# A change to a kernel

A Trainium2 kernel in raw Bass. Each change is traced through the code before it is run; then its result is given, and at the end why.

## The inputs

The reference program's inputs, by name, type and shape:

~~~text
x: float32 [4, 384, 64, 64]
L0_conv_ln_w: float32 [384]
L0_conv_ln_b: float32 [384]
L0_conv_in_proj_w: float32 [1536, 384]
L0_conv_conv_w: float32 [768, 1, 4]
L0_conv_conv_b: float32 [768]
L0_conv_x_proj_w: float32 [56, 768]
L0_conv_dt_w: float32 [768, 24]
L0_conv_dt_b: float32 [768]
L0_conv_A_log: float32 [768, 16]
L0_conv_D: float32 [768]
L0_conv_out_proj_w: float32 [384, 768]
L1_conv_qkv_w: float32 [1152, 384]
L1_conv_proj_w: float32 [384, 384]
L1_conv_proj_b: float32 [384]
~~~

## The kernel

This version passes the check below. Parts that the changes do not touch are left out, as marked.

~~~python
from contextlib import ExitStack
import numpy as np
import concourse.bass as bass
from concourse import mybir
F32 = mybir.dt.float32
ALU = mybir.AluOpType
ACT = mybir.ActivationFunctionType
AX = mybir.AxisListType
P = 128
NBATCH, DIM, L = 4, 384, 4096
NJ = DIM // P
CH = 512
CPB = L // CH
NCH = NBATCH * CPB
DIN = 2 * DIM
ND = DIN // P
NS = 16
RANK = DIM // 16
NT = CH // P
HALO = 3
GROUP_PARTS = 4
HEADS, HD, WIN = 8, DIM // 8, 64
HP = 64
NU = HEADS // 2
BY_POOL = (2, 5, 8, 11)
BY_DVE = tuple(n for n in range(NS) if n not in BY_POOL)
# ... lines 27 to 32 stand in the diff
def build(nc, x, ln_w, ln_b, w_in, conv_w, conv_b, w_x, w_dt, dt_b, a_log, d_skip, w_out,
          w_q, w_k, w_v, w_p, proj_b, out):
    xc_d = nc.dram_tensor("xc_spill", (NCH + 1, P, ND, CH), F32).ap()
    z_d = nc.dram_tensor("z_spill", (NCH + 1, P, ND, CH), F32).ap()
    bc_d = nc.dram_tensor("bc_spill", (NCH + 1, 2 * NS, CH), F32).ap()
    x1_d = nc.dram_tensor("x1", (NCH + 1, P, NJ, CH), F32).ap()
    with ExitStack() as ctx:
        ident = ctx.enter_context(nc.sbuf_tensor("ident", [P, P], F32))
        quarter = ctx.enter_context(nc.sbuf_tensor("quarter", [P, P], F32))
        mean_w = ctx.enter_context(nc.sbuf_tensor("mean_w", [P, P], F32))
        eps_col = ctx.enter_context(nc.sbuf_tensor("eps_col", [P, 1], F32))
        stats = ctx.enter_context(nc.sbuf_tensor("stats", [P, (NCH + 1) * NJ * 6], F32))
        gsc = ctx.enter_context(nc.sbuf_tensor("gsc", [P, NCH], F32))
        gbi = ctx.enter_context(nc.sbuf_tensor("gbi", [P, NCH], F32))
        input_statistics(nc, x, ident, quarter, mean_w, eps_col, stats)
        group_affine(nc, "in", stats, quarter, eps_col, gsc, gbi)
        scan_layer(nc, x, ln_w, ln_b, w_in, conv_w, conv_b, w_x, w_dt, dt_b, a_log, d_skip, w_out,
                   xc_d, z_d, bc_d, x1_d, ident, mean_w, eps_col, stats, gsc, gbi)
        group_affine(nc, "mid", stats, quarter, eps_col, gsc, gbi)
        attention_layer(nc, x1_d, w_q, w_k, w_v, w_p, proj_b, out, ident, gsc, gbi)
def input_statistics(nc, x, ident, quarter, mean_w, eps_col, stats):
    RX = 4
    with ExitStack() as ctx:
# ... lines 56 to 61 left out
        def _(sp):
            with sp.Fori(0, NCH // RX) as g:
# ... lines 64 to 67 left out
        def _(dve):
            dve.sem_inc(done, RX * NJ)
            nc.vector.memset(stats[:, 0:NJ * 6], 0.0)
            nc.vector.memset(eps_col[:], 1e-5)
            nc.vector.memset(mean_w[:], 1.0 / DIM)
            with dve.Fori(0, NCH // RX) as g:
                for r in range(RX):
                    dve.wait_ge(loaded[r], g * 16 + 16)
                    for j in range(NJ):
                        at = (g * RX + (r + 1)) * (NJ * 6) + j * 6
                        nc.vector.bn_stats(stats[:, bass.ds(at, 6)], xt[:, r, j, :]).then_inc(done, 1)
# ... lines 79 to 94 left out
def group_affine(nc, tag, stats, quarter, eps_col, gsc, gbi):
    with ExitStack() as ctx:
# ... lines 97 to 109 left out
        def _(dve):
            per = CPB * NJ * 6
            for b in range(NBATCH):
                s = stats[:, NJ * 6 + b * per:NJ * 6 + (b + 1) * per]
# ... lines 114 to 117 left out
            nc.vector.tensor_tensor(dev[:], mv[:, :, 0], pm[:, 0:NBATCH], ALU.subtract).then_inc(dv, 1)
            dve.wait_ge(dv, 6)
            nc.vector.tensor_tensor(sq[:], dev[:], dev[:], ALU.mult).then_inc(dv, 1)
            dve.wait_ge(dv, 7)
            nc.vector.tensor_tensor(sq[:], sq[:], mv[:, :, 1], ALU.add).then_inc(dv, 1)
            dve.wait_ge(ac, 2)
            nc.vector.scalar_tensor_tensor(out=bi[:], in0=pm[:, 0:NBATCH], scalar=-1.0, in1=rs[:],
                                           op0=ALU.mult, op1=ALU.mult).then_inc(dv, 1)
# ... lines 126 to 137 left out
        def _(act):
# ... lines 139 to 142 left out
            nc.scalar.activation(rs[:], rs[:], ACT.Exp, scale=-0.5).then_inc(ac, 1)
            act.wait_ge(ac, 2)
def scan_layer(nc, x, ln_w, ln_b, w_in, conv_w, conv_b, w_x, w_dt, dt_b, a_log, d_skip, w_out,
               xc_d, z_d, bc_d, x1_d, ident, mean_w, eps_col, stats, gsc, gbi):
    with ExitStack() as ctx:
        def sb(name, shape):
            return ctx.enter_context(nc.sbuf_tensor(name, shape, F32))
        def sem(name):
            return ctx.enter_context(nc.semaphore(name))
# ... lines 152 to 155 left out
        cw = sb("cw", [P, ND, HALO + 1])
        cb = sb("cb", [P, ND])
        dtb = sb("dtb", [P, ND])
        dsk = sb("dsk", [P, ND])
        neg_a = sb("neg_a", [P, ND, NS])
        lnw = sb("lnw", [P, NJ])
        lnb = sb("lnb", [P, NJ])
        in_b = sb("in_b", [P, 2 * ND])
        xs = sb("xs", [P, NJ, CH])
        xn = sb("xn", [P, NJ, CH])
        xb = sb("xb", [P, 2, HALO + CH])
        halo = sb("halo", [P, ND, HALO])
# ... lines 168 to 173 stand in the diff
        sp_w = sb("sp_w", [P, CH])
        sp_r = sb("sp_r", [P, CH])
        dt = sb("dt", [P, 2, CH])
        u = sb("u", [P, 2, CH])
        xj = sb("xj", [P, 2, CH])
        zj = sb("zj", [P, 2, CH])
        dx = sb("dx", [P, CH])
        bb = sb("bb", [P, NS, CH])
        cc = sb("cc", [P, NS, CH])
        dbx = sb("dbx", [P, RH, CH])
        h = sb("h", [P, RH, CH])
        hc = sb("hc", [P, RC, CH])
        state = sb("state", [P, ND, NS])
        yt_s = sb("yt_s", [P, CH])
        yg = sb("yg", [P, ND, CH])
        def bank(name):
            return ctx.enter_context(nc.psum_tensor(name, [P, 512], F32))
# ... lines 191 to 194 left out
        p_g = [bank("p_g0"), bank("p_g1")]
# ... lines 196 to 201 left out
        s_hcv = sem("hc_dve")
        s_hcg = sem("hc_pool")
        s_hcf = sem("hc_used")
# ... lines 205 to 216 left out
        s_res = sem("residual_done")
        s_stat = sem("stats_done")
        s_lna = sem("ln_act")
        s_lnm = sem("ln_mm")
        s_lnd = sem("ln_dve")
        s_im = sem("in_mm")
        s_iev = sem("in_copied")
        s_cv = sem("conv_done")
        s_si = sem("silu_done")
        s_xm = sem("x_mm")
        s_xd = sem("xd_done")
        s_rl = sem("residual_loaded")
        s_xl = sem("x_loaded")
        s_os = sem("x1_stored")
        s_xcs = [sem(f"xc_stored{k}") for k in range(3)]
        s_zs = [sem(f"z_stored{k}") for k in range(3)]
        s_bcs = sem("bc_stored")
        s_bl = [sem(f"b_loaded{q}") for q in range(4)]
        s_cl = [sem(f"c_loaded{q}") for q in range(4)]
        s_xjl = [sem("xj_loaded0"), sem("xj_loaded1")]
# ... lines 237 to 242 stand in the diff
                with eng.Fori(0, CPB - 1) as c:
                    body(b * CPB + c, "chunk", b)
                body(b * CPB + (CPB - 1), "last", b)
        @block.sync
        def _(sp):
            for dst, src in ((win, w_in), (wx, w_x), (wdt, w_dt), (wout, w_out), (cw, conv_w), (cb, conv_b),
                             (dtb, dt_b), (dsk, d_skip), (neg_a, a_log), (lnw, ln_w), (lnb, ln_b)):
                sp.dma_start(dst[:], src).then_inc(s_w, 16)
# ... lines 251 to 257 stand in the diff
                sp.dma_start(xc_d[q, :, 2 * k:2 * k + 2, :], xc[:, 2 * k:2 * k + 2, :]).then_inc(s_xcs[k], 16)
                sp.dma_start(z_d[q, :, 2 * k:2 * k + 2, :], zt[:]).then_inc(s_zs[k], 16)
            def store_bc(q):
                sp.wait_ge(s_xd, q + 1)
                sp.dma_start(bc_d[q], xd[32:64, :]).then_inc(s_bcs, 16)
            def load_b(q, k):
                src = bc_d[q, 4 * k:4 * k + 4, :].rearrange("(o n) t -> o n t", o=1).to_broadcast([P, 4, CH])
                sp.dma_start(bb[:, 4 * k:4 * k + 4, :], src).then_inc(s_bl[k], 16)
            def load_c(q, k):
                src = bc_d[q, NS + 4 * k:NS + 4 * k + 4, :].rearrange("(o n) t -> o n t", o=1).to_broadcast([P, 4, CH])
                sp.dma_start(cc[:, 4 * k:4 * k + 4, :], src).then_inc(s_cl[k], 16)
            def load_tile(i, d):
                m, r = i * ND + d, d % 2
                if not isinstance(m, int):
                    sp.compute_val(i * 16 + 16)
                    sp.compute_val(m + C_ONE)
                sp.wait_ge(s_gate, m + C_ONE)
                if d % 2 == 0:
                    sp.wait_ge(s_xcs[d // 2], i * 16 + 16)
# ... lines 277 to 283 stand in the diff
            sp.wait_ge(s_bcs, 16)
            for k in range(4):
                load_b(0, k)
                load_c(0, k)
            load_tile(0, 0)
            def body(i, kind, b):
                if kind == "image":
# ... lines 291 to 304 stand in the diff
                        store_bc(q)
                        load_tile(q, 0)
                        sp.wait_ge(s_bcs, q * 16 + 16)
                        for k in range(4):
                            e = i * (ND * NS) + 5 * NS + 4 * k + 4
                            sp.wait_ge(s_dbx, e + C_DBX)
                            load_b(q, k)
                            v = i * (ND * NDV) + 5 * NDV + sum(n < 4 * k + 4 for n in BY_DVE) + C_HCV
                            g = i * (ND * NPL) + 5 * NPL + sum(n < 4 * k + 4 for n in BY_POOL)
                            sp.compute_val(v)
                            sp.compute_val(g)
                            sp.wait_ge(s_hcv, v)
# ... lines 317 to 326 stand in the diff
            sp.wait_ge(s_xjl[0], (NCH * 3 + 1) * 16)
            sp.wait_ge(s_zjl[0], (NCH * 3 + 1) * 16 + C_ONE)
        @block.scalar
        def _(act):
            act.sem_inc(s_exp, C_EXP)
            act.sem_inc(s_jit, C_JIT)
            act.sem_inc(s_yts, C_ONE)
            act.preload_act_table_set(EXP_LN)
            act.wait_ge(s_w, 16 * 11)
            nc.scalar.activation(neg_a[:], neg_a[:], ACT.Exp).then_inc(s_prepa, 1)
            act.wait_ge(s_prepm, 1)
            nc.scalar.activation(in_b[:], p_dt[:, 0:2 * ND], ACT.Copy).then_inc(s_prepa, 1)
            act.wait_ge(s_prepa, 2)
            act.wait_ge(s_prep, 8)
            def scale(q, j):
                if j == 0:
                    act.wait_ge(s_xl, q * 16 + 16)
                    act.wait_ge(s_prep, 8)
                at = bass.ds(q % NCH, 1)
                nc.scalar.activation(xs[:, j, :], xs[:, j, :], ACT.Identity, scale=gsc[:, at],
# ... lines 347 to 373 stand in the diff
                    act.wait_ge(s_cv, q * 36 + 6 * t + 5)
                    nc.scalar.activation(xc[:, t, :], xc[:, t, :], ACT.Silu, bias=cb[:, t:t + 1]).then_inc(s_si, 1)
                act.wait_ge(s_iev, q * 12 + 4 * k + 4)
                nc.scalar.activation(zt[:], zt[:], ACT.Silu).then_inc(s_si, 1)
                act.preload_act_table_set(EXP_LN)
            def copy_xd(q):
                act.wait_ge(s_xm, q + 1)
                act.wait_ge(s_bcs, q * 16)
                act.wait_ge(s_dtm, q * ND)
                nc.scalar.activation(xd[:], p_g[1][0:64, :], ACT.Copy).then_inc(s_xd, 1)
            def softplus(i, d, step):
# ... lines 385 to 389 left out
                elif step == 1:
                    act.wait_ge(s_jit, m * 6 + 1 + C_JIT)
                    nc.scalar.activation(sp_e[:], sp_e[:], ACT.Exp, scale=-1.0).then_inc(s_jit, 1)
                elif step == 2:
                    nc.scalar.activation(sp_r[:], p_dt[:], ACT.Relu, bias=dtb[:, d:d + 1]).then_inc(s_jit, 1)
                elif step == 3:
                    act.wait_ge(s_xjl[r], (i * 3 + d // 2 + 1) * 16)
                    act.wait_ge(s_dxu, m)
                    nc.scalar.activation(dx[:], xj[:, r, :], ACT.Copy, scale=dsk[:, d:d + 1]).then_inc(s_jit, 1)
                elif step == 4:
                    act.wait_ge(s_dt, m * 4 + 1)
                    nc.scalar.activation(sp_l[:], sp_w[:], ACT.Ln).then_inc(s_jit, 1)
                else:
                    act.wait_ge(s_re, m + 1)
                    nc.scalar.activation(sp_e[:], sp_e[:], ACT.Square, scale=0.5 ** 0.5).then_inc(s_jit, 1)
            def copy_y(i, d):
                m = i * ND + d
                act.wait_ge(s_hcf, m * NS + C_HCF)
                act.wait_ge(s_yb, m + C_ONE)
                nc.scalar.activation(yt_s[:], p_yt[(d + 1) % 2][:], ACT.Copy).then_inc(s_yts, 1)
            def prepare(q):
                for j in range(NJ):
                    scale(q, j)
                for j in range(NJ):
                    square(q, j)
                ln_rstd(q)
                exp_rstd(q)
                for k in range(12):
                    copy_in(q, k)
                    if k % 4 == 3:
                        silu(q, k // 4)
                copy_xd(q)
            prepare(0)
            for s in range(6):
                softplus(0, 0, s)
            def body(i, kind, b):
                if kind == "image":
                    return
                q = i + 1
                for d in range(ND):
                    m = i * ND + d
                    for n in range(NS):
                        if n == 0:
                            act.wait_ge(s_dt, m * 4 + 4)
# ... lines 434 to 461 stand in the diff
        def _(dve):
            dve.sem_inc(s_scan, C_SCAN)
            dve.sem_inc(s_hcv, C_HCV)
            dve.sem_inc(s_res, C_RES)
            dve.sem_inc(s_gate, C_ONE)
            dve.sem_inc(s_state, C_ONE)
            nc.vector.memset(p_yt[1][:], 0.0).then_inc(s_prep, 1)
            nc.vector.memset(zj[:, 1, :], 0.0).then_inc(s_prep, 1)
            nc.vector.memset(yg[:], 0.0).then_inc(s_prep, 1)
            nc.vector.memset(halo[:], 0.0).then_inc(s_prep, 1)
            dve.wait_ge(s_w, 16 * 11)
            dve.wait_ge(s_prepa, 1)
            nc.vector.tensor_scalar(neg_a[:], neg_a[:], -1.0, None, ALU.mult).then_inc(s_prep, 1)
            dve.wait_ge(s_prepm, 1)
            for j in range(NJ):
                nc.vector.tensor_scalar(win[:, j, :], win[:, j, :], lnw[:, j:j + 1], None, ALU.mult)\
                    .then_inc(s_prep, 1)
            dve.wait_ge(s_prep, 8)
# ... lines 480 to 491 stand in the diff
                if step == 0:
# ... lines 493 to 499 stand in the diff
                    if t % 2 == 0:
                        dve.wait_ge(s_xcs[t // 2], q * 16)
                    nc.vector.tensor_scalar(xc[:, t, :], xb[:, r, 0:CH], cw[:, t, 0:1], None, ALU.mult)\
                        .then_inc(s_cv, 1)
                elif step < 5:
                    dve.wait_ge(s_cv, base + step)
                    nc.vector.scalar_tensor_tensor(out=xc[:, t, :], in0=xb[:, r, step - 1:step - 1 + CH],
                                                   scalar=cw[:, t, step - 1:step], in1=xc[:, t, :],
                                                   op0=ALU.mult, op1=ALU.add).then_inc(s_cv, 1)
                else:
                    nc.vector.tensor_copy(halo[:, t, :], xb[:, r, CH:CH + HALO]).then_inc(s_cv, 1)
            def clear_halo(q, b):
                dve.wait_ge(s_cv, q * 36)
                nc.vector.memset(halo[:], 0.0).then_inc(s_prep, 1)
                dve.wait_ge(s_prep, b * 2 + 10)
            def softplus(i, d, step):
                m = i * ND + d
                if step == 0:
                    dve.wait_ge(s_jit, m * 6 + 2 + C_JIT)
                    nc.vector.tensor_scalar(sp_w[:], sp_e[:], 1.0, None, ALU.add).then_inc(s_dt, 1)
                elif step == 1:
                    dve.wait_ge(s_jit, m * 6 + 5 + C_JIT)
                    nc.vector.scalar_tensor_tensor(out=sp_w[:], in0=sp_w[:], scalar=1.0, in1=sp_l[:],
                                                   op0=ALU.subtract, op1=ALU.subtract).then_inc(s_dt, 1)
                elif step == 2:
# ... lines 525 to 528 left out
                else:
                    dve.wait_ge(s_dt, m * 4 + 3)
                    dve.wait_ge(s_exp, m * NS)
                    dve.wait_ge(s_u, m)
                    nc.vector.tensor_tensor(dt[:, d % 2, :], sp_r[:], sp_w[:], ALU.subtract).then_inc(s_dt, 1)
            def gate(i, d):
                m, e, r = i * ND + d, (d - 1) % ND, (d + 1) % 2
                dve.wait_ge(s_yb, m + 1 + C_ONE)
                if d > 0:
                    dve.wait_ge(s_zjl[r], (i * 3 + e // 2 + 1) * 16 + C_ONE)
                else:
                    dve.wait_ge(s_zjl[r], i * (3 * 16) + C_ONE)
                if d == 1:
                    dve.wait_ge(s_om, i * NJ + NJ)
                nc.vector.tensor_tensor(yg[:, e, :], zj[:, r, :], p_yb[:], ALU.mult).then_inc(s_gate, 1)
            def residual(i, j):
# ... lines 545 to 555 stand in the diff
                dve.wait_ge(s_dbx, e + 1 + C_DBX)
                if (n - RH) % NS in BY_DVE:
                    back = BY_DVE.index((n - RH) % NS) + 1 - (NDV if n < RH else 0)
                    dve.wait_ge(s_hcv, m * NDV + back + C_HCV)
                else:
                    dve.wait_ge(s_hcg, m * NPL + BY_POOL.index(n - RH) + 1)
                dve.wait_ge(s_state, m * 4 + n // 4 + C_ONE)
                nc.vector.tensor_tensor_scan(h[:, n % RH, :], p_da[n % 2][:], dbx[:, n % RH, :],
                                             state[:, d, n:n + 1], ALU.mult, ALU.add).then_inc(s_scan, 1)
            def times_c(i, d, n):
                e = (i * ND + d) * NS + n
                dve.wait_ge(s_scan, e + 1 + C_SCAN)
                dve.wait_ge(s_hcf, e + 1)
                if n % 4 == 0 and d == 0:
                    dve.wait_ge(s_cl[n // 4], i * 16 + 16)
                nc.vector.tensor_tensor(hc[:, n % RC, :], h[:, n % RH, :], cc[:, n, :], ALU.mult).then_inc(s_hcv, 1)
            def keep_state(i, d, k):
                dve.wait_ge(s_scan, (i * ND + d) * NS + 4 * k + 4 + C_SCAN)
                nc.vector.tensor_copy(state[:, d, 4 * k:4 * k + 4], h[:, :, CH - 1]).then_inc(s_state, 1)
            def prepare(q):
                for j in range(NJ):
                    centre(q, j)
                for j in range(NJ):
                    normalise(q, j)
                for t in range(ND):
                    for s in range(6):
                        conv(q, t, s)
            prepare(0)
            for s in range(4):
                softplus(0, 0, s)
            def body(i, kind, b):
                if kind == "image":
                    dve.wait_ge(s_state, i * (ND * 4) + C_ONE)
                    dve.wait_ge(s_scan, i * (ND * NS) + C_SCAN)
                    nc.vector.memset(state[:], 0.0).then_inc(s_prep, 1)
                    return
                dve.wait_ge(s_prep, b * 2 + 9)
                q = i + 1
                for d in range(ND):
                    for n in range(NS):
                        scan(i, d, n)
                        if n and n - 1 in BY_DVE:
# ... lines 598 to 623 stand in the diff
            for j in range(NJ):
                residual(NCH, j)
                statistics(NCH, j)
        @block.gpsimd
        def _(pool):
            pool.sem_inc(s_dbx, C_DBX)
            pool.sem_inc(s_u, C_U)
            def relu_e(i, d):
                m = i * ND + d
                pool.wait_ge(s_jit, m * 6 + 3 + C_JIT)
                nc.gpsimd.tensor_tensor(sp_r[:], sp_r[:], sp_e[:], ALU.add).then_inc(s_re, 1)
            def dt_x(i, d):
# ... lines 636 to 638 left out
                pool.wait_ge(s_dbx, m * NS)
                nc.gpsimd.tensor_tensor(u[:, r, :], dt[:, r, :], xj[:, r, :], ALU.mult).then_inc(s_u, 1)
            def times_b(i, d, n):
# ... lines 642 to 646 left out
                pool.wait_ge(s_scan, m * NS + n + 1)
                nc.gpsimd.tensor_tensor(dbx[:, n % RH, :], u[:, d % 2, :], bb[:, n, :], ALU.mult)\
                    .then_inc(s_dbx, 1)
            def times_c(i, d, n):
                e = (i * ND + d) * NS + n
# ... lines 652 to 655 left out
                nc.gpsimd.tensor_tensor(hc[:, n % RC, :], h[:, n % RH, :], cc[:, n, :], ALU.mult)\
# ... lines 657 to 659 left out
            def body(i, kind, b):
                if kind == "image":
                    return
                for d in range(ND):
                    for n in range(NS):
# ... lines 665 to 677 left out
        @block.tensor
        def _(pe):
            pe.sem_inc(s_hcf, C_HCF)
            pe.sem_inc(s_yb, C_ONE)
            pe.wait_ge(s_w, 16 * 11)
            for t in range(2 * ND):
                for j in range(NJ):
                    last = nc.tensor.matmul(p_dt[:, t:t + 1], win[:, j, t * P:(t + 1) * P], lnb[:, j:j + 1],
                                            start=j == 0, stop=j == NJ - 1)
            last.then_inc(s_prepm, 1)
            pe.wait_ge(s_prepa, 2)
# ... lines 689 to 695 stand in the diff
            def variance(q):
# ... lines 697 to 706 stand in the diff
                    pe.wait_ge(s_lna, q * 8 + 7)
                else:
                    pe.wait_ge(s_iev, q * 12 + k - 1)
                for j in range(NJ):
                    last = nc.tensor.matmul(p_g[(k + 1) % 2][:], win[:, j, t * P:(t + 1) * P], xn[:, j, :],
                                            start=j == 0, stop=j == NJ - 1)
                last.then_inc(s_im, 1)
            def project_x(q):
                pe.wait_ge(s_si, q * 9 + 8)
                pe.wait_ge(s_iev, q * 12 + 11)
                for t in range(ND):
                    last = nc.tensor.matmul(p_g[1][0:64, :], wx[:, t, :], xc[:, t, :], start=t == 0, stop=t == ND - 1)
                last.then_inc(s_xm, 1)
            def project_dt(i, d):
                m = i * ND + d
                if d == 0:
                    pe.wait_ge(s_xd, i + 1)
# ... lines 724 to 733 stand in the diff
                    pe.wait_ge(s_res, i * NJ + 1 + C_RES)
                for t in range(ND):
                    last = nc.tensor.matmul(p_g[j % 2][:], wout[:, t, j, :], yg[:, t, :],
                                            start=t == 0, stop=t == ND - 1)
                last.then_inc(s_om, 1)
            def add_skip(i, d):
                m = i * ND + d
                pe.wait_ge(s_jit, m * 6 + 4 + C_JIT)
                pe.wait_ge(s_yts, m + C_ONE)
                for b in range(NT):
                    last = nc.tensor.matmul(p_yt[d % 2][:, b * P:(b + 1) * P], dx[:, b * P:(b + 1) * P], ident[:],
                                            start=b == 0, stop=False, is_transpose=True, skip_group_check=True)
                last.then_inc(s_dxu, 1)
            def add_state(i, d, n):
                m = i * ND + d
                if n in BY_DVE:
                    pe.wait_ge(s_hcv, m * NDV + BY_DVE.index(n) + 1 + C_HCV)
                else:
                    pe.wait_ge(s_hcg, m * NPL + BY_POOL.index(n) + 1)
                for b in range(NT):
                    last = nc.tensor.matmul(p_yt[d % 2][:, b * P:(b + 1) * P], hc[:, n % RC, b * P:(b + 1) * P],
                                            ident[:], start=False, stop=n == NS - 1, is_transpose=True,
                                            skip_group_check=True)
                last.then_inc(s_hcf, 1)
            def turn_back(i, d):
# ... lines 759 to 761 left out
                for b in range(NT):
                    last = nc.tensor.matmul(p_yb[:, b * P:(b + 1) * P], yt_s[:, b * P:(b + 1) * P], ident[:],
                                            start=True, stop=True, is_transpose=True)
                last.then_inc(s_yb, 1)
            def prepare(q):
                mean(q)
                variance(q)
                for k in range(12):
                    project_in(q, k)
                project_x(q)
            prepare(0)
            project_dt(0, 0)
            def body(i, kind, b):
                if kind == "image":
                    return
                q = i + 1
# ... lines 778 to 794 stand in the diff
                                project_dt(i, d + 1)
                            else:
                                project_dt(q, 0)
                        add_state(i, d, n)
# ... lines 799 to 805 stand in the diff
            return ctx.enter_context(nc.sbuf_tensor(name, shape, F32))
        def sem(name):
            return ctx.enter_context(nc.semaphore(name))
        def bank(name, shape=(P, 512)):
            return ctx.enter_context(nc.psum_tensor(name, list(shape), F32))
        wq = sb("wq", [P, NJ, NU, P])
        wk = sb("wk", [P, NJ, NU, P])
        wv = sb("wv", [P, NJ, DIM])
        wp = sb("wp", [P, NU, NJ, P])
        pb = sb("pb", [P, NJ])
        x1s = sb("x1s", [P, 2, NJ, CH])
        xn = sb("axn", [P, 2, NJ, CH])
# ... lines 818 to 833 left out
        s_xl = [sem("a_x0"), sem("a_x1")]
        s_os = [sem("a_out0"), sem("a_out1")]
# ... lines 836 to 851 left out
        def pairs(eng, body):
            with eng.Fori(0, NCH // 2) as half:
# ... lines 854 to 856 left out
        def _(sp):
            for dst, src in ((wq, w_q), (wk, w_k), (wv, w_v), (wp, w_p), (pb, proj_b)):
                sp.dma_start(dst[:], src).then_inc(s_w, 16)
            for s in s_os:
                sp.sem_inc(s, C_ATT)
            sp.dma_start(x1s[:, 0], x1[1]).then_inc(s_xl[0], 16)
            def body(g, half, r):
                if r == 0:
                    sp.wait_ge(s_os[1], half * 16 + C_ATT)
                else:
                    sp.wait_ge(s_os[0], half * 16 + 16 + C_ATT)
                sp.dma_start(x1s[:, 1 - r], x1[(g + 1) % NCH + 1]).then_inc(s_xl[1 - r], 16)
                sp.wait_ge(s_pd, g * NJ + NJ + C_ATT)
                sp.dma_start(out[g], x1s[:, r]).then_inc(s_os[r], 16)
            pairs(sp, body)
            sp.wait_ge(s_os[0], NCH // 2 * 16 + C_ATT)
            sp.wait_ge(s_os[1], NCH // 2 * 16 + C_ATT)
            sp.wait_ge(s_xl[0], (NCH // 2 + 1) * 16)
        @block.scalar
        def _(act):
            act.sem_inc(s_ptc, C_ATT)
            def scale(g, r, loads):
                act.wait_ge(s_xl[r], loads)
                act.wait_ge(s_vm, g * NT - NT + C_ATT)
                act.wait_ge(s_zero, 1)
                at = bass.ds(g % NCH, 1)
                for j in range(NJ):
                    nc.scalar.activation(xn[:, r, j, :], x1s[:, r, j, :], ACT.Identity, scale=gsc[:, at],
                                         bias=gbi[:, at]).then_inc(s_xn, 1)
# ... lines 886 to 898 left out
            def exps(g, s):
                w = g * NT + s
                act.wait_ge(s_dv, w * 7 + 4 + C_ATT)
                nc.scalar.activation(pr[:, s % 2], pr[:, s % 2], ACT.Exp, scale=HD ** -0.5).then_inc(s_ex, 1)
# ... lines 903 to 908 left out
            scale(0, 0, 16)
            for k in range(8):
                copy_qk(0, 0, k)
            def body(g, half, r):
                scale(g + 1, 1 - r, half * 16 + (16 if r == 0 else 32))
# ... lines 914 to 923 left out
        def _(dve):
# ... lines 925 to 935 left out
            def maxima(g, s):
# ... lines 937 to 941 left out
                for a in range(2):
# ... lines 943 to 945 left out
                    nc.vector.tensor_tensor(pr[:, r, :, a, :], v, m, ALU.subtract).then_inc(s_dv, 1)
            def normalise(g, s):
                w, r = g * NT + s, s % 2
                dve.wait_ge(s_ex, w + 1)
                nc.vector.tensor_reduce(sm[:, r], pr[:, r], AX.X, ALU.add).then_inc(s_dv, 1)
                dve.wait_ge(s_dv, w * 7 + 5 + C_ATT)
                nc.vector.reciprocal(ri[:, r], sm[:, r]).then_inc(s_dv, 1)
                dve.wait_ge(s_dv, w * 7 + 6 + C_ATT)
                flat = pr[:, r].rearrange("p u a k -> p (u a) k")
                inv = ri[:, r].rearrange("p u (a o) -> p (u a) o", o=1).to_broadcast([P, HEADS, WIN])
                nc.vector.tensor_tensor(flat, flat, inv, ALU.mult).then_inc(s_dv, 1)
# ... lines 957 to 963 left out
            def add(g, r, j):
                dve.wait_ge(s_pm, g * NJ + j + 1 + C_ATT)
                nc.vector.scalar_tensor_tensor(out=x1s[:, r, j, :], in0=p_d[j % 2][:], scalar=pb[:, j:j + 1],
                                               in1=x1s[:, r, j, :], op0=ALU.add, op1=ALU.add).then_inc(s_pd, 1)
            def body(g, half, r):
                for s in range(NT):
# ... lines 970 to 973 left out
                    normalise(g, s)
                copy_o(g, r, NT - 1)
                for j in range(NJ):
                    add(g, r, j)
            pairs(dve, body)
        @block.tensor
        def _(pe):
# ... lines 981 to 984 left out
            def project_qk(g, r, k):
# ... lines 986 to 992 left out
                for j in range(NJ):
                    last = nc.tensor.matmul(p_d[k % 2][:], w[:, j, k % NU, :], xn[:, r, j, :],
                                            start=j == 0, stop=j == NJ - 1)
                last.then_inc(s_qk, 1)
            def values(g, r, s):
                w = g * NT + s
                pe.wait_ge(s_vcd, w * 2 + C_ATT)
                for j in range(NJ):
                    last = nc.tensor.matmul(p_v[:, 0:DIM], xn[:, r, j, s * P:(s + 1) * P], wv[:, j, :],
                                            start=j == 0, stop=j == NJ - 1)
                last.then_inc(s_vm, 1)
            def scores(g, r, s):
# ... lines 1005 to 1011 left out
                for a in range(2):
                    for uu in range(NU):
                        for c in range(2):
                            at = slice(s * P + c * WIN, s * P + (c + 1) * WIN)
                            last = nc.tensor.matmul(
# ... lines 1017 to 1019 left out
                last.then_inc(s_sm, 1)
            def turn(g, s):
# ... lines 1022 to 1024 left out
                for uu in range(NU):
                    last = nc.tensor.matmul(p_t[:, uu * P:(uu + 1) * P],
                                            pr[:, s % 2, uu].rearrange("p a k -> p (a k)"), ident[:],
                                            start=True, stop=True, is_transpose=True)
                last.then_inc(s_pt, 1)
            def weigh(g, s):
# ... lines 1031 to 1036 left out
                for a in range(2):
                    for uu in range(NU):
                        for c in range(2):
                            at = slice(uu * P + c * WIN, uu * P + (c + 1) * WIN)
                            last = nc.tensor.matmul(
                                p_o[a][64 * a:64 * a + 64, at], vs[64 * a:64 * a + 64, s % 2, c, uu, :],
                                pt[64 * a:64 * a + 64, uu, c * WIN:(c + 1) * WIN], start=True, stop=True)
                last.then_inc(s_om, 1)
            def project(g, r, j):
# ... lines 1046 to 1051 left out
                for uu in range(NU):
                    last = nc.tensor.matmul(p_d[j % 2][:], wp[:, uu, j, :], ot[:, r, uu, :],
                                            start=uu == 0, stop=uu == NU - 1)
                last.then_inc(s_pm, 1)
# ... lines 1056 to 1071 left out
def kernel(**inputs):
# ... lines 1073 to 1083 left out
    x = a["x"].reshape(NBATCH, P, NJ, CPB, CH).transpose(0, 3, 1, 2, 4).reshape(NCH, P, NJ, CH)
# ... lines 1085 to 1090 left out
    laid = {
# ... lines 1092 to 1095 left out
        "conv_w": tiles(a["conv_w"].reshape(DIN, HALO + 1)),
# ... lines 1097 to 1111 left out
    for name, v in laid.items():
        v = np.ascontiguousarray(v)
        arrays[f"in_{name}"] = v
        args[name] = nc.dram_tensor(f"in_{name}", v.shape, mybir.dt.from_np(v.dtype), kind="ExternalInput").ap()
    out = nc.dram_tensor("out_0", (NCH, P, NJ, CH), F32, kind="ExternalOutput").ap()
# ... lines 1117 to 1120 left out
~~~

## The check

Each version is built for the chip and then run in the instruction-level simulator with its race detector on. The run must end, and the outputs must be finite and agree with the reference within bounds. A version can fail by a data race, a semaphore race, a deadlock, NaN or inf, wrong values, a read of memory that it has not written, or a refusal by the build. The simulator fills memory that was never written with NaN and refuses most reads of bytes that still belong to an earlier tile.

## Change 1, to the kernel above

~~~diff
--- before.py
+++ after.py
@@ -27,6 +27,10 @@
 NDV, NPL = len(BY_DVE), len(BY_POOL)
 RH = 4
 RC = 8
+MEAN_AT, CENTRE_AT, OUT_AT, VAR_AT, NORM_AT = 5, 7, 7, NS + 4, NS + 9
+IN_AT, IN_STEP = 2 * NS - 4, 3
+CONV_AT = IN_AT + 4
+X_AT = IN_AT + 12 * IN_STEP + 7
 EXP_LN = "natural_log_exp_and_others"
 C_SCAN, C_HCV, C_HCF, C_DBX, C_EXP, C_U, C_RES, C_JIT, C_ONE = 4, 4, RC, NS, NS, 1, NJ, 6, 1
 C_ATT = 8
@@ -168,6 +172,7 @@
         xc = sb("xc", [P, ND, CH])
         zt = sb("zt", [P, 2, CH])
         rstd = zt[:, 0, :]
+        squares = [zt[:, 0, :], zt[:, 1, :], xb[:, 0, 0:CH]]
         xd = sb("xd", [64, CH])
         sp_e = sb("sp_e", [P, CH])
         sp_l = sb("sp_l", [P, CH])
@@ -237,6 +242,8 @@
         s_zjl = [sem("zj_loaded0"), sem("zj_loaded1")]
         block = ctx.enter_context(nc.Block())
         N_LOADS = 12
+        def in_tile(k):
+            return 2 * (k // 4) + k % 2, k % 4 >= 2
         def chunks(eng, body):
             with eng.Fori(0, NBATCH) as b:
                 body(b * CPB, "image", b)
@@ -251,7 +258,7 @@
             for s in s_zjl:
                 sp.sem_inc(s, C_ONE)
             def load_x(q, at):
-                sp.wait_ge(s_os, q * 16)
+                sp.wait_ge(s_lnd, q * 6)
                 sp.dma_start(xs[:], x[at]).then_inc(s_xl, 16)
             def store_silu(q, k):
                 sp.wait_ge(s_si, q * 9 + 3 * k + 3)
@@ -277,7 +284,8 @@
                     sp.wait_ge(s_zs[d // 2], i * 16 + 16)
                 sp.dma_start(xj[:, r, :], xc_d[i, :, d, :]).then_inc(s_xjl[r], 16)
                 sp.dma_start(zj[:, r, :], z_d[i, :, d, :]).then_inc(s_zjl[r], 16)
-            load_x(0, 0)
+            sp.dma_start(xs[:], x[0]).then_inc(s_xl, 16)
+            load_x(1, 1)
             for k in range(3):
                 store_silu(0, k)
             store_bc(0)
@@ -291,14 +299,16 @@
                     return
                 q = i + 1
                 for d in range(ND):
+                    if d == 0:
+                        sp.wait_ge(s_im, i * 12 + 12)
+                        sp.dma_start(xn[:], x[(i + (NCH - 1)) % NCH]).then_inc(s_rl, 16)
+                    if d == 1:
+                        sp.wait_ge(s_stat, i * NJ + NJ)
+                        sp.dma_start(x1_d[i], xn[:]).then_inc(s_os, 16)
+                    if d == 2:
+                        load_x(q + 1, (q + 1) % NCH)
                     if d < ND - 1:
                         load_tile(i, d + 1)
-                    if d == 0:
-                        sp.wait_ge(s_lnm, i * 2 + 2)
-                        sp.dma_start(xs[:], x[(i + (NCH - 1)) % NCH]).then_inc(s_rl, 16)
-                        sp.wait_ge(s_stat, i * NJ + NJ)
-                        sp.dma_start(x1_d[i], xs[:]).then_inc(s_os, 16)
-                        load_x(q, q % NCH)
                     if 2 <= d < 5:
                         store_silu(q, d - 2)
                     if d == 5:
@@ -317,10 +327,11 @@
                             sp.wait_ge(s_hcg, g)
                             load_c(q, k)
             chunks(sp, body)
-            sp.wait_ge(s_lnm, NCH * 2 + 2)
-            sp.dma_start(xs[:], x[NCH - 1]).then_inc(s_rl, 16)
+            sp.wait_ge(s_im, NCH * 12 + 12)
+            sp.dma_start(xn[:], x[NCH - 1]).then_inc(s_rl, 16)
             sp.wait_ge(s_stat, NCH * NJ + NJ)
-            sp.dma_start(x1_d[NCH], xs[:]).then_inc(s_os, 16)
+            sp.dma_start(x1_d[NCH], xn[:]).then_inc(s_os, 16)
+            sp.wait_ge(s_xl, (NCH + 2) * 16)
             sp.wait_ge(s_os, (NCH + 1) * 16)
             for s in s_xcs + s_zs + s_bl + s_cl:
                 sp.wait_ge(s, (NCH + 1) * 16)
@@ -347,27 +358,29 @@
                                      bias=gbi[:, at]).then_inc(s_lna, 1)
             def square(q, j):
                 act.wait_ge(s_lnd, q * 6 + j + 1)
-                nc.scalar.activation(xs[:, j, :], xn[:, j, :], ACT.Square).then_inc(s_lna, 1)
+                if j == 0:
+                    act.wait_ge(s_zs[2], q * 16)
+                    act.wait_ge(s_cv, q * 36)
+                nc.scalar.activation(squares[j], xs[:, j, :], ACT.Square).then_inc(s_lna, 1)
             def ln_rstd(q):
                 act.wait_ge(s_lnm, q * 2 + 2)
-                act.wait_ge(s_zs[2], q * 16)
                 nc.scalar.activation(rstd, p_g[0][:], ACT.Ln, bias=eps_col[:, 0:1]).then_inc(s_lna, 1)
             def exp_rstd(q):
                 act.wait_ge(s_lna, q * 8 + 7)
                 nc.scalar.activation(rstd, rstd, ACT.Exp, scale=-0.5).then_inc(s_lna, 1)
             def copy_in(q, k):
-                t = k // 2
+                t, is_z = in_tile(k)
                 act.wait_ge(s_im, q * 12 + k + 1)
-                if k % 2 == 0:
+                if not is_z:
                     act.wait_ge(s_cv, q * 36 + 6 * (t - 1) if t >= 2 else q * 36 + 0)
-                    nc.scalar.activation(xb[:, t % 2, HALO:], p_g[1][:], ACT.Identity,
+                    nc.scalar.activation(xb[:, t % 2, HALO:], p_g[(k + 1) % 2][:], ACT.Identity,
                                          bias=in_b[:, t:t + 1]).then_inc(s_iev, 1)
                 else:
                     if t == 0:
                         act.wait_ge(s_lnd, q * 6 + 6)
                     elif t % 2 == 0:
                         act.wait_ge(s_zs[t // 2 - 1], q * 16 + 16)
-                    nc.scalar.activation(zt[:, t % 2, :], p_g[0][:], ACT.Identity,
+                    nc.scalar.activation(zt[:, t % 2, :], p_g[(k + 1) % 2][:], ACT.Identity,
                                          bias=in_b[:, ND + t:ND + t + 1]).then_inc(s_iev, 1)
             def silu(q, k):
                 for t in (2 * k, 2 * k + 1):
@@ -434,28 +447,30 @@
                         act.wait_ge(s_scan, m * NS + n - 1 + C_SCAN)
                         nc.scalar.activation(p_da[n % 2][:], dt[:, d % 2, :], ACT.Exp,
                                              scale=neg_a[:, d, n:n + 1]).then_inc(s_exp, 1)
-                        if n == 2:
+                        if n == 3:
                             copy_y(i, d)
                         if 8 <= n < 14:
                             if d < ND - 1:
                                 softplus(i, d + 1, n - 8)
                             else:
                                 softplus(q, 0, n - 8)
-                        if d == 1:
-                            if n < 3:
-                                scale(q, n)
-                            if 6 <= n < 9:
-                                square(q, n - 6)
-                            if n == 12:
-                                ln_rstd(q)
-                            if n == 13:
-                                exp_rstd(q)
-                        if 2 <= d < 5 and n in (3, 5, 7, 9):
-                            copy_in(q, 4 * (d - 2) + (n - 3) // 2)
-                        if d == 5 and n == 5:
+                        g = d * NS + n
+                        if MEAN_AT - 2 < g <= MEAN_AT + 1:
+                            scale(q, g - MEAN_AT + 1)
+                        if CENTRE_AT + 4 <= g < CENTRE_AT + 7:
+                            square(q, g - CENTRE_AT - 4)
+                        if g == VAR_AT + 4:
+                            ln_rstd(q)
+                        if g == VAR_AT + 5:
+                            exp_rstd(q)
+                        k = g - IN_AT - 4
+                        if k % IN_STEP == 0 and 0 <= k // IN_STEP < 12:
+                            copy_in(q, k // IN_STEP)
+                        k = g - CONV_AT - 14
+                        if k % 12 == 0 and 0 <= k // 12 < 3:
+                            silu(q, k // 12)
+                        if g == X_AT + 7:
                             copy_xd(q)
-                    if 2 <= d < 5:
-                        silu(q, d - 2)
             chunks(act, body)
             copy_y(NCH, 0)
         @block.vector
@@ -480,12 +495,12 @@
             def centre(q, j):
                 if j == 0:
                     dve.wait_ge(s_lnm, q * 2 + 1)
-                    dve.wait_ge(s_im, q * 12)
-                nc.vector.tensor_tensor(xn[:, j, :], xs[:, j, :], p_g[1][:], ALU.subtract).then_inc(s_lnd, 1)
+                nc.vector.tensor_tensor(xs[:, j, :], xs[:, j, :], p_g[1][:], ALU.subtract).then_inc(s_lnd, 1)
             def normalise(q, j):
                 if j == 0:
                     dve.wait_ge(s_lna, q * 8 + 8)
-                nc.vector.tensor_tensor(xn[:, j, :], xn[:, j, :], rstd, ALU.mult).then_inc(s_lnd, 1)
+                    dve.wait_ge(s_os, q * 16)
+                nc.vector.tensor_tensor(xn[:, j, :], xs[:, j, :], rstd, ALU.mult).then_inc(s_lnd, 1)
             def conv(q, t, step):
                 r = t % 2
                 base = q * 36 + 6 * t
@@ -493,7 +508,7 @@
                     dve.wait_ge(s_cv, base)
                     nc.vector.tensor_copy(xb[:, r, 0:HALO], halo[:, t, :]).then_inc(s_cv, 1)
                 elif step == 1:
-                    dve.wait_ge(s_iev, q * 12 + 2 * t + 1)
+                    dve.wait_ge(s_iev, q * 12 + 4 * (t // 2) + t % 2 + 1)
                     dve.wait_ge(s_cv, base + 1)
                     if t == 0:
                         dve.wait_ge(s_xm, q)
@@ -545,11 +560,11 @@
                 dve.wait_ge(s_om, i * NJ + j + 1)
                 if j == 0:
                     dve.wait_ge(s_rl, i * 16 + 16)
-                nc.vector.tensor_tensor(xs[:, j, :], xs[:, j, :], p_g[j % 2][:], ALU.add).then_inc(s_res, 1)
+                nc.vector.tensor_tensor(xn[:, j, :], xn[:, j, :], p_g[j % 2][:], ALU.add).then_inc(s_res, 1)
             def statistics(i, j):
                 dve.wait_ge(s_res, i * NJ + j + 1 + C_RES)
                 dve.wait_ge(s_prep, 8)
-                nc.vector.bn_stats(stats[:, bass.ds(i * (NJ * 6) + j * 6, 6)], xs[:, j, :]).then_inc(s_stat, 1)
+                nc.vector.bn_stats(stats[:, bass.ds(i * (NJ * 6) + j * 6, 6)], xn[:, j, :]).then_inc(s_stat, 1)
             def scan(i, d, n):
                 m, e = i * ND + d, (i * ND + d) * NS + n
                 dve.wait_ge(s_exp, e + 1 + C_EXP)
@@ -598,26 +613,26 @@
                             times_c(i, d, n - 1)
                         if n % 4 == 3:
                             keep_state(i, d, n // 4)
-                        if n == 4:
+                        if n == 6:
                             gate(i, d)
                         if n in (9, 13, 14, 15):
                             if d < ND - 1:
                                 softplus(i, d + 1, max(n - 12, 0))
                             else:
                                 softplus(q, 0, max(n - 12, 0))
-                        if d == 0 and n in (9, 12, 15):
-                            residual(i, n // 3 - 3)
-                            statistics(i, n // 3 - 3)
-                        if d == 1:
-                            if 5 <= n < 8:
-                                centre(q, n - 5)
-                            if n == 15:
-                                for j in range(NJ):
-                                    normalise(q, j)
-                                if kind == "last":
-                                    clear_halo(q, b)
-                        if 2 <= d < 5 and n >= 4:
-                            conv(q, 2 * (d - 2) + (n - 4) // 6, (n - 4) % 6)
+                        g = d * NS + n
+                        if g in (OUT_AT + 4, OUT_AT + 7, OUT_AT + 11):
+                            j = (g - OUT_AT) // 3 - 1
+                            residual(i, j)
+                            statistics(i, j)
+                        if CENTRE_AT <= g < CENTRE_AT + NJ:
+                            centre(q, g - CENTRE_AT)
+                        if NORM_AT <= g < NORM_AT + NJ:
+                            normalise(q, g - NORM_AT)
+                        if g == CONV_AT - 1 and kind == "last":
+                            clear_halo(q, b)
+                        if CONV_AT <= g < CONV_AT + 6 * ND:
+                            conv(q, (g - CONV_AT) // 6, (g - CONV_AT) % 6)
                     times_c(i, d, NS - 1)
             chunks(dve, body)
             gate(NCH, 0)
@@ -689,7 +704,7 @@
             pe.wait_ge(s_prep, 8)
             def mean(q):
                 pe.wait_ge(s_lna, q * 8 + 3)
-                pe.wait_ge(s_res, q * NJ + 2)
+                pe.wait_ge(s_xd, q)
                 for j in range(NJ):
                     last = nc.tensor.matmul(p_g[1][:], mean_w[:], xs[:, j, :], start=j == 0, stop=j == NJ - 1)
                 last.then_inc(s_lnm, 1)
@@ -697,10 +712,11 @@
                 pe.wait_ge(s_lna, q * 8 + 6)
                 pe.wait_ge(s_res, q * NJ + 3)
                 for j in range(NJ):
-                    last = nc.tensor.matmul(p_g[0][:], mean_w[:], xs[:, j, :], start=j == 0, stop=j == NJ - 1)
+                    last = nc.tensor.matmul(p_g[0][:], mean_w[:], squares[j], start=j == 0, stop=j == NJ - 1)
                 last.then_inc(s_lnm, 1)
             def project_in(q, k):
-                t = k // 2 + ND * (k % 2)
+                t, is_z = in_tile(k)
+                t += ND * is_z
                 if k == 0:
                     pe.wait_ge(s_lnd, q * 6 + 6)
                 elif k == 1:
@@ -724,10 +740,12 @@
                 pe.wait_ge(s_jit, m * 6 - 3 + C_JIT)
                 nc.tensor.matmul(p_dt[:], wdt[:, d * P:(d + 1) * P], xd[0:RANK, :], start=True, stop=True)\
                     .then_inc(s_dtm, 1)
-            def project_out(i, j):
+            def project_out(i, j, prepares=True):
                 if j == 0:
                     pe.wait_ge(s_gate, i * ND + 1 + C_ONE)
                     pe.wait_ge(s_iev, i * 12 + 12)
+                elif j == 1 and prepares:
+                    pe.wait_ge(s_lnd, i * 6 + 9)
                 elif j == 1:
                     pe.wait_ge(s_xd, i + 1)
                 else:
@@ -778,17 +796,19 @@
                 for d in range(ND):
                     add_skip(i, d)
                     for n in range(NS):
-                        if n == 3:
+                        g = d * NS + n
+                        if n == 4:
                             turn_back(i, d)
-                        if d == 0 and n in (6, 9, 12):
-                            project_out(i, n // 3 - 2)
-                        if d == 1 and n == 3:
+                        if g in (OUT_AT, OUT_AT + 3, OUT_AT + 6):
+                            project_out(i, (g - OUT_AT) // 3)
+                        if g == MEAN_AT:
                             mean(q)
-                        if d == 1 and n == 9:
+                        if g == VAR_AT:
                             variance(q)
-                        if 2 <= d < 5 and n in (1, 3, 5, 7):
-                            project_in(q, 4 * (d - 2) + n // 2)
-                        if d == 5 and n == 0:
+                        k = g - IN_AT
+                        if k % IN_STEP == 0 and 0 <= k // IN_STEP < 12:
+                            project_in(q, k // IN_STEP)
+                        if g == X_AT:
                             project_x(q)
                         if n == 6:
                             if d < ND - 1:
@@ -799,7 +819,7 @@
             chunks(pe, body)
             turn_back(NCH, 0)
             for j in range(NJ):
-                project_out(NCH, j)
+                project_out(NCH, j, prepares=False)
 def attention_layer(nc, x1, w_q, w_k, w_v, w_p, proj_b, out, ident, gsc, gbi):
     with ExitStack() as ctx:
         def sb(name, shape):
~~~

### Trace

1. The hunks, in order.
- Constants: `MEAN_AT`=5, `CENTRE_AT`=7, `OUT_AT`=7, `VAR_AT`=20, `NORM_AT`=25, `IN_AT`=28, `CONV_AT`=32, `X_AT`=71.
- `squares` aliases `zt[:,0]`, `zt[:,1]`, `xb[:,0,0:CH]`.
- `in_tile` gives the order x, x, z, z per pair.
- SP: `load_x` waits `s_lnd`; prefetch one chunk ahead; residual load and `x1_d` store move to `xn`; tail waits.
- ACT: `square` target and waits, `copy_in` banks, new slots.
- DVE: `centre` in place on `xs`, `normalise` waits `s_os`, `conv` count on `s_iev`, `residual`/`statistics` on `xn`, new slots.
- PE: `mean` waits `s_xd`, `variance` reads `squares`, `project_out` j=1 waits `s_lnd`, new slots.

2. Slots, with g = 16d+n and q = i+1.
- ACT: `scale` 4, 5, 6; `square` 11–13; `ln_rstd` 24; `exp_rstd` 25; `copy_in` 32+3k (32..65); `silu` 46, 58, 70; `copy_xd` 78.
- PE: `mean` 5; `project_out` 7, 10, 13; `variance` 20; `project_in` 28+3k (28..61); `project_x` 71.
- DVE: `centre` 7–9; `residual` 11, 14, 18 with j = 0, 1, 2; `normalise` 25–27; `clear_halo` 31; `conv` 32..67.
The increments per chunk on `s_lna` (8), `s_lnd` (6), `s_lnm` (2), `s_iev` (12), `s_cv` (36) and `s_si` (9) keep their number and, `s_iev` apart, their order.

3. `xs`. Can a load overwrite live data? `load_x(q)` waits `s_lnd >= q*6`, the third `normalise(q-1)`. That instruction follows `wait_ge(s_lna, q*8+8)` for its chunk, a count that includes the three squares; `centre` followed `mean` through `s_lnm`. All readers have finished. `load_x(1,1)` waits 6; trip i=31 waits 198, and 33 chunks give 198. Load q+1 is issued only after chunk q was normalised, so one DMA at a time feeds `s_xl`. Loads: 2+32 = 34 = `NCH+2`, the tail count.

4. `centre` writes `xs` after `s_lnm >= q*2+1`. `square` j reads after `s_lnd >= q*6+j+1`. `normalise` reads what the same engine wrote in `centre`; the Trainium skill, page "VectorE: DVE Perf Modes", states that such a read needs a semaphore, and the chain `s_lnd` → `square` → `s_lna` → `normalise` supplies it. The dropped `s_im` wait guarded `xn`, which `centre` no longer touches.

5. `xn`. The residual load waits `s_im >= i*12+12`, all of `project_in(i)`. `residual` j=0 waits `s_rl`; the store waits `s_stat >= i*3+3`; `normalise(q)` waits `s_os >= q*16`, the store of trip i (16 at i=0, 512 at i=31, 0 in the prologue). The next load follows `project_in(q)`, which waited `s_lnd >= q*6+6`. The tail wait is 396 = 33·12. The ring closes at each link.

6. `squares`. Writes against earlier readers: j=0 waits `s_zs[2] >= q*16`, the last `zt` store of chunk q-1, and `s_cv >= q*36`, every `conv` of chunk q-1; j=1 and j=2 are issued behind those waits. `variance` reads after `s_lna >= q*8+6`, so all three regions are written first. Later writes:
- `ln_rstd` on `zt[:,0]` waits `s_lnm >= q*2+2`.
- `conv` step 0 on `xb[:,0,0:3]` follows the DVE wait on `s_lna >= q*8+8`, which lies behind `ln_rstd`.
- `copy_in` k=0 and k=3 come later on ACT than that same `s_lnm` wait.
- k=2 overwrites `rstd` after `s_lnd >= q*6+6`.
Each operand is fp32 SBUF of [128, 512], legal for ACT and PE.

7. Bank `p_g[1]`, per trip: `mean` waits `s_xd >= q`, which is `copy_xd(q-1)`. `centre` reads. `project_out` j=1 waits `i*6+9` = q*6+3, the third `centre`. `residual(1)` reads. `project_in` k=0 comes after `variance`, which waited `s_res >= q*3+3` = i*3+3+`C_RES`, all three residuals. That wait also covers the `s_res` wait dropped from the next `mean`. `project_x` waits `s_iev >= q*12+11`, copy k=10, the last copy from this bank. The tail uses `s_xd >= 33`, and 33 copies occur.

8. Bank `p_g[0]`: `project_out` 0 waits `s_iev >= i*12+12` (k=11); j=2 waits `residual(0)`; `variance` waits all residuals; k=1 waits `ln_rstd`; k ≥ 2 waits copy k-2 on the same bank. The Trainium skill, page "PSUM — Partial Sum Buffer", forbids two engines on one bank at once, and each hand-over here has a semaphore.

9. Indices. `in_tile` gives k=0..3 → (0,x), (1,x), (0,z), (1,z), and k=8..11 → (4,x), (5,x), (4,z), (5,z). PE and ACT both use `p_g[(k+1)%2]`; weight column `t+ND*is_z` matches bias column `ND+t`. `conv` waits counts 1, 2, 5, 6, 9, 10, that is k = 0, 1, 4, 5, 8, 9, the x copies. `silu` waits `4k+4`, the second z copy. `copy_in` for t=2 waits `s_cv` 6, tile 0 finished with `xb[:,0]`. Prefetch `x[(q+1)%NCH]` meets scale column `q%NCH` one trip later.

10. Cycles among compute engines? ACT at slot g needs scan g-2, DVE `times_c(n)` needs `add_state(n-8)`.
- PE 5 needs ACT 6, hence scan 4, which needs nothing from PE in this tile.
- PE 7 needs `gate` at DVE 6 ← `turn_back` at PE 4 ← `copy_y` at ACT 3.
- PE 10 ← DVE 9; PE 13 ← DVE 11; PE 20 ← DVE 18 and ACT 13.
- DVE 25 ← ACT 25 ← ACT 24 ← PE 20; PE 28 ← DVE 27.
- `conv` step 1 at 33, 39, 45, 51, 57, 63 ← ACT 32, 35, 44, 47, 56, 59.
- x copies at 44, 47, 56, 59 ← DVE 37, 43, 49, 55.
- `silu` 46, 58, 70 ← DVE 42, 54, 66; PE 71 ← ACT 70.
- `project_in` k ≥ 2 ← ACT 26+3k; `copy_xd` 78 ← `project_dt(i,5)` at PE 70.
Of the edges listed, only PE 5 points forward, and that edge resolved. The waits of `turn_back` and the Pool loop body are left out.

11. Cycles through SP? The store needs DVE 18 and feeds DVE 25. `load_tile(i,2)` needs gate 22 and feeds ACT 27. `load_x` needs DVE 27; `load_tile(i,3)` needs gate 38 and feeds ACT 43. `store_silu` 0 needs ACT 46 and feeds ACT 50; store 1 sits behind gate 54 and ACT 58 and feeds ACT 62. `load_tile(q,0)` needs gate 86 and feeds ACT 91. Every producer slot precedes its consumer.

12. `clear_halo` at 31 waits `s_cv >= q*36` and then `s_prep >= b*2+10` before `conv` at 32. `silu` ends with `preload_act_table_set(EXP_LN)`, so the exps that now follow it inside a tile have their set. No SBUF or PSUM tensor is added. On sequencer register use by the new index expression the Trainium skill does not say.

13. Weighing. No printed line shows an unordered access, an unmet count or a wrong index. The riskiest new access is `square` writing `xb[:,0,0:CH]` and both halves of `zt`, closed by `act.wait_ge(s_zs[2], q * 16)` and `act.wait_ge(s_cv, q * 36)`. The remaining risk lies in the omitted Pool schedule and in builder limits. The version should pass.

Verdict before the run: it passes the check (chance of passing: 80 in 100).

### Result

The version failed with a data race.

~~~text
RaceCondition: Single-core race (core 0)
READ(cc) without proper synchronization with prior op WRITE(cc) that updates c_loaded2 to 32, but this READ only waited on c_loaded2 >= 16. The prior op is SDMA packets on HWDGE queue of SP (qSPDynamicHW) engines 0,1,2,3,4,5,6,7,8,9,10,11,12,13,14,15 (#89 on engine 0).
Prior Instruction I-551 :  SP DMACopy out=[dt.float32@cc_set+4096:[[8192, 128], [1, 2048]], R64[SP_bcreg0_lo:SP_bcreg0_hi]] in=[dt.float32@bc_spill_set:R[SP_tmp_549][[0, 128], [1, 2048]], R64[SP_bcreg0_lo:SP_bcreg0_hi]] queue=qSPDynamicHW mode=Copy oob_is_err=True cce_op=AluOpType.bypass single_packet=False ant_dge_precooked=True  update:S[c_loaded2]+=16
Current Instruction I-2779 : DVE TensorTensor wait:S[hc_used]>=R[DVE_tmp_2776] out=[dt.float32@hc_set+512:[[4096, 128], [1, 512]]] in=[dt.float32@h_set+512:[[2048, 128], [1, 512]], dt.float32@cc_set+4608:[[8192, 128], [1, 512]]] op=AluOpType.mult  update:S[hc_dve]++1
~~~

## Trying a fix

The DVE read is `times_c` for n = 9: `cc_set+4608` is 9·512, in block k = 2. The DMA, `load_c(1, 2)`, raises `c_loaded2` to 32; the reader had seen only 16. `times_c` waits on `s_cl[n // 4]` only when `n % 4 == 0`, but 8 is in `BY_POOL`, so DVE never waits on `s_cl[2]`. Before the change, `residual(i, 0)` at slot 9 waited on `s_rl`, raised by a later DMA on the same SP queue; that evidently covered `times_c(9)`, which runs at slot 10. `OUT_AT + 4` moves the residual to slot 11. The first DVE read of each block needs its own wait: n = 0, 4, 9, 12. That keeps the new schedule, unlike moving the residual back. Pool's waits are left out.

~~~diff
--- before.py
+++ after.py
@@ -582,5 +582,5 @@
                 dve.wait_ge(s_scan, e + 1 + C_SCAN)
                 dve.wait_ge(s_hcf, e + 1)
-                if n % 4 == 0 and d == 0:
+                if d == 0 and n in (0, 4, 9, 12):
                     dve.wait_ge(s_cl[n // 4], i * 16 + 16)
                 nc.vector.tensor_tensor(hc[:, n % RC, :], h[:, n % RH, :], cc[:, n, :], ALU.mult).then_inc(s_hcv, 1)
~~~

In trip 1 the n = 9 read now waits for `s_cl[2]` at 32, and n = 10 follows it on DVE. The count i·16 + 16 is met by the load issued in the trip before, which waits on nothing from the reading trip, so no cycle arises. The next load waits on `s_hcv` past these reads, hence after the new wait. What remains is another access that leaned on the moved `s_rl` wait, likely only in the left-out Pool lines. Chance of passing: 82 in 100.

The patched version passed the check.

The run confirms that a DVE wait on `s_cl[2]` at n = 9 is enough for the check; the patched version was not run on a chip. The patch cures the fault and keeps every moved slot, giving up only the freedom of `times_c(9)` to start before its C rows have landed. The forecast's remark on Pool concerns left-out lines and is a guess. The earlier cover through `s_rl` was read from the code, not run alone.

## Why change 1 failed

A reader must be ordered behind the completion of the DMA whose data it reads. The message applies that rule, and the Trainium skill, page "DMA: Bandwidth & Descriptors", says that only the full count shows that all the data landed. Before the change the `s_rl` wait likely gave that order: the same page states that a semaphore write lands only after the earlier writes of its SDMA engine. A chip could be harmed too, since DVE may read the previous chunk's C.

The trace in hindsight. No step visited `cc` or `s_cl`. Step 2 listed "`residual` 11, 14, 18" without setting it against the old n = 9, 12, 15. Step 5 read "`residual` j=0 waits `s_rl`" only as a guard for `xn`. The trace assumed that moving a wait later affects only the buffer it was written for, and steps 10 and 11 tested the new slots for cycles, not for lost ordering. Listing the DVE instructions that now precede the `s_rl` wait would have led to the `times_c` guard and to `BY_POOL`. Step 13's "No printed line shows an unordered access" is therefore false. The patched version passed with that guard alone changed, so the check met no second fault.

To carry over. When a rescheduling moves a wait on a DMA semaphore later in an engine's stream, list the reads that now run before it and check that each is still ordered behind the load it consumes, by its own wait or by an earlier one. Evaluate a guard such as `n % 4 == 0` against the indices that engine really handles.
